# A change to a kernel

A Trainium2 kernel in raw Bass. Each change is traced through the code before it is run; then its result is given, and at the end why.

## The inputs

From the reference program:

~~~python
kernel_name = 'mk_vit_tower_cls_d2_tok_img1024_r4_8c9fb9'
~~~

The reference program's inputs, by name, type and shape:

~~~text
x: float32 [64, 3, 96, 96]
cls_tok: float32 [1, 1, 256]
L0_tok_W: float32 [256, 768]
L0_tok_b: float32 [256]
L0_tok_cls_token: float32 [1, 1, 256]
L0_tok_pos_embedding: float32 [1, 37, 256]
L0_attn_Wq: float32 [256, 256]
L0_attn_Wk: float32 [256, 256]
L0_attn_Wv: float32 [256, 256]
L0_attn_Wo: float32 [256, 256]
L0_ffn_Wr: float32 [256, 8]
L0_ffn_br: float32 [8]
L0_ffn_W1: float32 [8, 256, 1024]
L0_ffn_b1: float32 [8, 1024]
L0_ffn_W2: float32 [8, 1024, 256]
L0_ffn_b2: float32 [8, 256]
L1_attn_Wq: float32 [256, 256]
L1_attn_Wk: float32 [256, 256]
L1_attn_Wv: float32 [256, 256]
L1_attn_Wgamma: float32 [256, 16]
L1_attn_Wf: float32 [256, 16]
L1_attn_Wg1: float32 [256, 16]
L1_attn_Wg2: float32 [16, 256]
L1_attn_Wo: float32 [256, 256]
L1_attn_norm_w: float32 [256]
L1_ffn_W1: float32 [1024, 256]
L1_ffn_b1: float32 [1024]
L1_ffn_W2: float32 [256, 1024]
L1_ffn_b2: float32 [256]
~~~

## The kernel

This version passes the check below. Parts that the changes do not touch are left out, as marked.

~~~python
from contextlib import ExitStack, contextmanager
from itertools import count
import numpy as np
import concourse.bass as bass
from concourse import mybir
F32 = mybir.dt.float32
F32R = mybir.dt.float32r
BF16 = mybir.dt.bfloat16
ALU = mybir.AluOpType
ACT = mybir.ActivationFunctionType
AX = mybir.AxisListType
P = 128
IMAGES = 64
SEQ = 38
PATCHES = SEQ - 2
D = 256
HALVES = D // P
HEADS = 16
PAIRS = HEADS // 2
HPH = HEADS // HALVES
PPH = PAIRS // HALVES
HD = D // HEADS
PAD = 64
TOKENS = IMAGES * SEQ
TAIL = 16
QUAD = 2 * HD
TILES = TOKENS // P
CHUNKS = 8
CB = IMAGES // CHUNKS
CT = CB * SEQ
CP = CB * PATCHES
IP = CB // 2
KP = 768 // P
EXPERTS = 8
FF = 1024
FB = FF // P
MT = 4
EPS = 1e-5
# ... lines 39 to 42 left out
def stage(nc, *names):
    with ExitStack() as own:
# ... lines 45 to 50 left out
        for first, last in zip(firsts, lasts):
            nc.sync.sem_clear(range(first, last + 1))
        nc.all_engine_barrier()
def spread(ap, axis, n):
    wide = ap.unsqueeze(axis)
    shape = list(wide.shape)
    shape[axis] = n
# ... lines 58 to 138 stand in the diff
        def _(act):
            for raw, hi, lo in pairs:
                nc.scalar.activation(hi, raw, ACT.Copy).then_inc(hi_ready, 1)
        @block.vector
        def _(dve):
            for n, (raw, hi, lo) in enumerate(pairs):
                dve.wait_ge(hi_ready, n + 1)
                nc.vector.tensor_tensor(lo, raw, hi.bitcast(F32), ALU.subtract).then_inc(lo_ready, 1)
# ... lines 147 to 150 left out
        self.nc, self.bank, self.ident = nc, bank, ident
        self.RES, self.BN, self.MV, self.STD, self.XN = RES, BN, MV, STD, XN
        self.xh, self.xl = XH[:, :, 0:TOKENS], XL[:, :, 0:TOKENS]
        self.wh, self.wl, self.eps = wh, wl, eps
        self.product_banks, self.turn_banks = product_banks, turn_banks
        self.product, self.summed, self.bn_ready, self.mv_ready = product, summed, bn_ready, mv_ready
        self.std_ready, self.inv_ready, self.normed, self.turned = std_ready, inv_ready, normed, turned
        self.hi_ready, self.lo_ready = hi_ready, lo_ready
# ... lines 159 to 166 left out
        ts = slice(t * P, (t + 1) * P)
        passes = [x for k in range(HALVES) for x in split_products(
            self.xh[:, k, ts], self.xl[:, k, ts], self.wh[:, k, :], self.wl[:, k, :])]
        for n, (left, right) in enumerate(passes):
            mm = self.nc.tensor.matmul(self.sum_bank(t), left, right, start=(n == 0), stop=(n == len(passes) - 1))
        mm.then_inc(self.product, 1)
    def turn(self, pe, t):
        ring = len(self.turn_banks)
        pe.wait_ge(self.normed, t + 1)
        if t >= ring:
            pe.wait_ge(self.lo_ready, t - ring + 1)
        for m in range(HALVES):
            turn = self.nc.tensor.transpose(self.turn_bank(t)[:, m * P:(m + 1) * P],
                                            self.XN[:, t % 4, m * P:(m + 1) * P], self.ident[:, :])
        turn.then_inc(self.turned, 1)
# ... lines 182 to 204 left out
    def high(self, act, t):
        act.wait_ge(self.turned, t + 1)
        self.nc.scalar.activation(self.xh[:, :, t * P:(t + 1) * P],
                                  self.turn_bank(t).rearrange("p (m t) -> p m t", m=HALVES),
                                  ACT.Copy).then_inc(self.hi_ready, 1)
    def low(self, dve, t):
        dve.wait_ge(self.hi_ready, t + 1)
        ts = slice(t * P, (t + 1) * P)
        self.nc.vector.tensor_tensor(self.xl[:, :, ts], self.turn_bank(t).rearrange("p (m t) -> p m t", m=HALVES),
                                     self.xh[:, :, ts].bitcast(F32), ALU.subtract).then_inc(self.lo_ready, 1)
TURN_SEMAPHORES = ("product", "sum", "bn", "mv", "std", "inv", "normed", "turned", "x_hi", "x_lo")
def add_product_and_stats(nc, bank, RES, BN, MV, OH, OL, wh, wl, name, pool_work=None):
# ... lines 217 to 222 left out
            def _(pool):
                pool_work(pool, side)
# ... lines 225 to 248 left out
def build_tower(nc, ins, out):
    with ExitStack() as whole:
        numbers = count()
        def sb(ctx, name, shape, dt=F32, side="left"):
            name = f"{name}_{next(numbers)}"
            return ctx.enter_context(nc.sbuf_tensor(name, shape, dt, side=side))
        psum = whole.enter_context(nc.psum_tensor("bank", [P, 8, 512], F32))
        bank = [psum[:, i, :] for i in range(8)]
        RES = sb(whole, "residual", [P, TILES, D])
        XH = sb(whole, "x_hi", [P, HALVES, TOKENS], F32R)
        XL = sb(whole, "x_lo", [P, HALVES, TOKENS], F32R)
        BN = sb(whole, "bn", [P, TILES, 6])
        MV = sb(whole, "mean_var", [P, TILES, 2])
        STD = sb(whole, "std", [P, 3, TILES])
        XN = sb(whole, "normed_tiles", [P, 4, D])
        ident = sb(whole, "ident", [P, P])
        identb = sb(whole, "ident_bf16", [P, P], BF16)
        hmask = sb(whole, "head_mask", [P, HPH])
# ... lines 267 to 284 left out
        wh = sb(ctx, "tok_wh", [P, KP, D], F32R)
        wl = sb(ctx, "tok_wl", [P, KP, D], F32R)
# ... lines 287 to 291 left out
        raw = sb(ctx, "att_w", [P, 6, HALVES, D])
        ET = sb(ctx, "tokens_t", [P, HALVES, TOKENS])
        splits = [(raw[:, n], att["wh"][:, n], att["wl"][:, n]) for n in range(5)] + [(raw[:, 5], att["woh"][:], att["wol"][:])]
# ... lines 295 to 356 left out
                def turn(t):
                    pe.wait_ge(normed, t + 1)
                    if t >= 3:
                        pe.wait_ge(lo_ready, t - 2)
                    for m in range(HALVES):
                        turn = nc.tensor.transpose(bank[5 + t % 3][:, m * P:(m + 1) * P],
                                                   XN[:, t % 4, m * P:(m + 1) * P], ident[:, :])
                    turn.then_inc(turned, 1)
# ... lines 365 to 392 left out
                def high(t):
                    act.wait_ge(turned, t + 1)
                    nc.scalar.activation(XH[:, :, t * P:(t + 1) * P],
                                         bank[5 + t % 3][:, 0:D].rearrange("p (m t) -> p m t", m=HALVES),
                                         ACT.Copy).then_inc(hi_ready, 1)
# ... lines 398 to 442 left out
                def low(t):
                    dve.wait_ge(hi_ready, t + 1)
                    ts = slice(t * P, (t + 1) * P)
                    nc.vector.tensor_tensor(XL[:, :, ts], bank[5 + t % 3][:, 0:D].rearrange("p (m t) -> p m t", m=HALVES),
                                            XH[:, :, ts].bitcast(F32), ALU.subtract).then_inc(lo_ready, 1)
# ... lines 448 to 476 left out
                        nc.vector.tensor_reduce(att["emask"][:, :], hmask[:, :].rearrange("p (g e) -> p e g", e=2), AX.X,
                                                ALU.add).then_inc(pairs, 1)
# ... lines 479 to 523 left out
    Q, QS, K, KS, V = range(5)
    wh, wl, cos, sin, causal = b["wh"], b["wl"], b["cos"], b["sin"], b["causal"]
# ... lines 526 to 654 left out
            def keys_in_pair(k):
                dve.wait_ge(roped, IP * k + 4)
                for e in range(2):
                    nc.vector.tensor_scalar(KX[k % 2][:, 1, :, e, :], KT[:, 1], emask[:, e:e + 1], None,
                                            ALU.mult).then_inc(k_wide_1, 1)
# ... lines 660 to 736 left out
            def keys_in_pair(k):
                act.wait_ge(roped, IP * k + 2)
                for e in range(2):
                    nc.scalar.activation(KX[k % 2][:, 0, :, e, :], KT[:, 0], ACT.Copy,
                                         scale=emask[:, e:e + 1]).then_inc(k_wide_0, 1)
# ... lines 742 to 788 left out
def mixture(nc, sb, bank, ins, RES, BN, MV, STD, XN, XH, XL, ident, woh, wol):
    with ExitStack() as ctx:
# ... lines 791 to 815 left out
        spans = [range(t, min(t + MT, TILES)) for t in range(0, TILES, MT)]
        SP = len(spans)
        columns = [slice(s[0] * P, (s[-1] + 1) * P) for s in spans]
        steps = [(x, c) for x in range(EXPERTS) for c in range(SP)]
# ... lines 820 to 1120 left out
GATE_PARTS = (slice(0, HD), slice(32, 32 + HD), slice(64, 64 + HD))
GATE_ROWS = 64 + HD
def last_layer(nc, sb, psum, bank, ins, RES, BN, MV, STD, XN, XH, XL, xh_c, xl_c, ident, identb, hmask, out):
    Q, K, O = range(3)
    with ExitStack() as ctx:
        identr = sb(ctx, "ident_r", [P, P], F32R)
        wh = sb(ctx, "delta_wh", [P, 3, HALVES, D], F32R)
        wl = sb(ctx, "delta_wl", [P, 3, HALVES, D], F32R)
        wvfh = sb(ctx, "delta_wvfh", [P, HALVES, KINDS], F32R)
        wvfl = sb(ctx, "delta_wvfl", [P, HALVES, KINDS], F32R)
        wgh = sb(ctx, "delta_wgh", [P, HALVES, HD], F32R)
        wgl = sb(ctx, "delta_wgl", [P, HALVES, HD], F32R)
        wg2 = sb(ctx, "delta_wg2", [HD, D])
        same = sb(ctx, "same_head", [P, P])
        after = sb(ctx, "after", [P, P], F32R)
        here = sb(ctx, "from_here", [P, SEQ])
        free_row = sb(ctx, "free_row", [P, 4])
        emask = sb(ctx, "in_pair", [P, 2])
# ... lines 1139 to 1185 stand in the diff
        b2 = sb(ctx, "ffn_b2", [P, D])
        with ExitStack() as own:
# ... lines 1188 to 1204 left out
GROUPS = (range(0, LEAD), range(LEAD, 14), range(14, TILES))
def output_tail(nc, bank, ins, RES, BN, MV, STD, XN, XH, XL, ident, identr, G1, wg2s, woh, wol,
                w1, w2, b1, b2, up, down, ones, S, flat, tern, Y, shift, eps, late, emask, xh_c, xl_c):
    y = CHUNKS - 1
    VH, RX, OW, TS, GZ = (late[n] for n in ("VH1", "RX", "OW", "TS", "GZ"))
    pa_y = late["PA1"][:].rearrange("p i g x t -> p (i g) x t")
    vh_y = VH[:].rearrange("p i g d -> p (i g) d")
    scale = GZ[:, y % 3].rearrange("p i g -> p (i g)")
# ... lines 1213 to 1223 left out
        def cols(t):
            return slice(t * P, (t + 1) * P)
        def group(t):
            return next(n for n, g in enumerate(GROUPS) if t in g)
        def two_halves(tile):
            return tile.rearrange("p (m t) -> p m t", m=HALVES)
# ... lines 1230 to 1244 left out
        def _(sp):
            for dst, src in ((w1, "ffn_w1"), (w2, "ffn_w2"), (b1, "ffn_b1"), (b2, "ffn_b2")):
                sp.dma_start(dst[:], ins[src]).then_inc(loaded, 16)
            sp.wait_ge(loaded, 64)
# ... lines 1249 to 1598 left out
HALF = SEQ // 2
HB = 32
LANES = IP * HEADS
DECAYS = 4
KINDS = D + 2 * HEADS
# ... lines 1604 to 1606 left out
        "PA1": sb(ctx, "qk_and_ak1", [P, IP, HEADS, 2, SEQ], side="right"),
# ... lines 1608 to 1613 left out
def delta_buffers(sb, ctx, XN, late):
    spare = XN[:].rearrange("p t d -> p (t d)")
    products = 2 * (HALF - 1) * (HALF - 1)
    return {
# ... lines 1618 to 1631 left out
        "DS": sb(ctx, "decay", [P, DECAYS, HPH, SEQ]),
# ... lines 1633 to 1646 stand in the diff
        return PA[z % 2].rearrange("p i g x t -> p (i g) x t")
# ... lines 1648 to 1668 left out
    def lanes(j):
        return slice(j * LANES // 2, (j + 1) * LANES // 2)
    with stage(nc, "dproj", "sig", "silu", "k_sq", "k_n2", "k_max", "k_log", "k_inv",
               "k_unit", "in_pair", "dv_proj", "dv_sig", "dv_out", "z_parts", "z_act", "lf_whole", "lf_hi", "lf_lo",
               "scale_ready", "steps_ready", "d_log", "d_exp",
# ... lines 1674 to 1687 stand in the diff
                first = nxt == 0
# ... lines 1689 to 1694 stand in the diff
                        pe.wait_ge(t_back, 3 * z)
# ... lines 1696 to 1701 left out
                    for i, (left, right) in enumerate(passes):
                        mm = nc.tensor.matmul(bank[6 + n % 2][:, 0:CT], left, right,
                                              start=(i == 0), stop=(i == len(passes) - 1))
                    mm.then_inc(proj, 1)
# ... lines 1706 to 1711 stand in the diff
                                     start=True, stop=True).then_inc(k_n2, 1)
                def values(p):
                    if c is None:
                        return
                    if p == 0:
                        pe.wait_ge(in_hi, HALVES * (c + 1))
# ... lines 1718 to 1723 stand in the diff
                        pair(SH, p, k), pair(SL, p, k), wvfh[:, k, :], wvfl[:, k, :])]
                    for i, (left, right) in enumerate(passes):
                        mm = nc.tensor.matmul(bank[VALUE_BANKS[p]][:, 0:KINDS], left, right,
# ... lines 1727 to 1741 left out
                def score(p):
# ... lines 1743 to 1753 left out
                    for m in range(HALVES):
                        for e in range(2):
                            ts = slice((2 * m + e) * 2 * SEQ, (2 * m + e + 1) * 2 * SEQ)
                            for s in range(2):
                                for g in range(PPH):
                                    rows = slice(g * QUAD, (g + 1) * QUAD)
                                    mm = nc.tensor.matmul(psum[half(s), g, ts], KX[rows, m, 2 * p + s, e, :],
# ... lines 1761 to 1773 stand in the diff
                    if z is None:
# ... lines 1775 to 1845 left out
                def output(j):
# ... lines 1847 to 1853 left out
                    for p in (2 * j, 2 * j + 1):
                        for m in range(HALVES):
                            for s in range(2):
                                for g in range(PPH):
                                    lane = p * HEADS + m * HPH + 2 * g
                                    mm = nc.tensor.matmul(
# ... lines 1860 to 1881 stand in the diff
                second_half(1)
# ... lines 1883 to 1902 left out
        def _(act):
            def part(c, nxt, z, y):
# ... lines 1905 to 1926 left out
                def sigmoid(n):
                    if nxt is None:
                        return
                    act.wait_ge(proj, 4 * nxt + n + 1)
                    if 4 * nxt + n >= 2:
                        act.wait_ge(silu, 4 * nxt + n - 1)
                    nc.scalar.activation(SQ[:, n % 2], bank[6 + n % 2][:, 0:CT], ACT.Sigmoid).then_inc(sig, 1)
                def inverse_norms():
# ... lines 1935 to 1939 left out
                    for m in range(HALVES):
                        act.wait_ge(k_log, HALVES * nxt + m + 1)
                        nc.scalar.activation(NK[:, m, :], NK[:, m, :], ACT.Exp, scale=-0.5).then_inc(k_inv, 1)
                def decay(b):
# ... lines 1944 to 1946 left out
                    if CB * c + b >= DECAYS:
# ... lines 1948 to 1959 stand in the diff
                        return
                    n = len(T_BATCHES[k])
                    act.wait_ge(t_out, 3 * z + k + 1)
                    nc.scalar.activation(
                        TS[:, 0:LANES * HALF].rearrange("p (l t) -> p t l", t=HALF)[:, T_BATCHES[k][0]:T_BATCHES[k][-1] + 1],
                        bank[6 + k % 2][:, 0:n * LANES].rearrange("p (t l) -> p t l", t=n), ACT.Copy).then_inc(t_back, 1)
# ... lines 1966 to 1971 left out
                def solution(j):
# ... lines 1973 to 1975 left out
                    nc.scalar.activation(solved(y)[:, j * LANES // 4:(j + 1) * LANES // 4, :],
                                         bank[j][:, :].rearrange("p (l d) -> p l d", d=2 * HD), ACT.Copy).then_inc(u2_back, 1)
                def padded(m):
                    if nxt is None:
                        return
# ... lines 1981 to 1987 stand in the diff
                                         by_half(images(xl_c[:, m, nxt, :].bitcast(F32))), ACT.Copy).then_inc(in_lo, 1)
                def odd_out(j, s):
# ... lines 1990 to 1994 left out
                    nc.scalar.activation(OW[:, j, s], own_and_other(j, s)[:, :, :, 1], ACT.Copy,
                                         scale=emask[:, 1:2]).then_inc(o_odd, 1)
                def high_out(j, s):
                    if y is None:
# ... lines 1999 to 2004 stand in the diff
                forget_logs()
                nc.scalar.preload_act_table_set("sigmoid_and_others")
# ... lines 2007 to 2012 left out
                sigmoid(1)
                sigmoid_values(3)
                padded(0)
# ... lines 2016 to 2023 stand in the diff
# ... lines 2024 to 2042 left out
        def _(dve):
            def part(c, nxt, z, y):
# ... lines 2045 to 2084 left out
                def silu_of(n):
                    if nxt is None:
                        return
                    tensor, m = jobs[n]
                    dve.wait_ge(sig, 4 * nxt + n + 1)
                    nc.vector.tensor_tensor(buffers["QK"][nxt % 2][:, m, :, 0 if tensor == Q else 1, :],
                                            images(bank[6 + n % 2][:, 0:CT]), images(SQ[:, n % 2]),
                                            ALU.mult).then_inc(silu, 1)
# ... lines 2093 to 2098 left out
                def bounded(m):
                    if nxt is None:
                        return
                    dve.wait_ge(k_n2, HALVES * nxt + m + 1)
                    nc.vector.tensor_scalar(NK[:, m, :], bank[6 + m][:, 0:CT], 1e-24, None, ALU.max).then_inc(k_max, 1)
                def unit_key(m):
                    if nxt is None:
                        return
                    dve.wait_ge(k_inv, HALVES * nxt + m + 1)
                    nc.vector.tensor_tensor(buffers["QK"][nxt % 2][:, m, :, 1, :], buffers["QK"][nxt % 2][:, m, :, 1, :], images(NK[:, m, :]),
                                            ALU.mult).then_inc(k_unit, 1)
# ... lines 2110 to 2134 left out
                def whole_out(j, s):
# ... lines 2136 to 2138 left out
                    nc.vector.scalar_tensor_tensor(
                        out=OW[:, j, s], in0=own_and_other(j, s)[:, :, :, 0], scalar=emask[:, 0:1], in1=OW[:, j, s],
                        op0=ALU.mult, op1=ALU.add).then_inc(o_whole, 1)
                def low_out(j, s):
                    if y is None:
                        return
# ... lines 2145 to 2163 stand in the diff
                    dve.wait_ge(zeroed, 1)
                    for s in range(2):
                        nc.vector.tensor_scalar(
                            after[half(s), half(s)].rearrange("p (h s) -> p h s", h=2)[:, :, 0:HALF],
                            here[half(s), :].rearrange("p (h s) -> p h s", h=2), -1.0, 1.0,
                            ALU.mult, ALU.add).then_inc(masks, 1)
                    dve.wait_ge(masks, 1)
                    for s in range(2):
                        nc.vector.tensor_scalar(
                            after[half(s), half(1 - s)].rearrange("p (h s) -> p h s", h=2)[:, :, 0:HALF],
                            here[half(s), :].rearrange("p (h s) -> p h s", h=2), 1.0, free_row[half(s), 2:3],
# ... lines 2175 to 2181 stand in the diff
                log_forget()
                silu_of(0)
# ... lines 2184 to 2191 left out
                silu_of(2)
# ... lines 2193 to 2199 stand in the diff
                bounded(0)
# ... lines 2201 to 2223 left out
        def _(pool):
            def part(c, nxt, z, y):
# ... lines 2226 to 2236 left out
                def steps(b):
# ... lines 2238 to 2246 left out
                    nc.gpsimd.tensor_tensor(MS[:, b % 2], spread(LF[:, :, b // 2, heads].bitcast(F32), 3, SEQ),
                                            spread(spread(here[:, :], 1, HPH), 1, 2), ALU.mult).then_inc(steps_ready, 1)
                def square(m):
                    if nxt is None:
                        return
# ... lines 2252 to 2261 stand in the diff
                    pool.wait_ge(zeroed, 6)
# ... lines 2263 to 2277 stand in the diff
                    for i, ts in enumerate(spans):
                        pool.wait_ge(g1_out, i + 1)
# ... lines 2280 to 2285 stand in the diff
                part(*roles(k))
def ternary_ffn(nc, sb, bank, RES, XH, XL, out, w1t, w2t, b1, b2):
    with ExitStack() as ctx:
# ... lines 2289 to 2291 left out
        steps = [range(t, min(t + MT, TILES)) for t in range(0, TILES, MT)]
# ... lines 2293 to 2324 left out
            def _(act):
                for c, st in enumerate(steps):
                    n = len(st) * P
                    for f in range(FB):
                        i = FB * c + f
                        act.wait_ge(up_ready, i + 1)
                        if i >= 4:
                            act.wait_ge(h_lo, i - 3)
                        nc.scalar.activation(H[:, i % 4, 0:n], bank[i % 4][:, 0:n], ACT.Gelu,
                                             bias=b1[:, f:f + 1]).then_inc(acted, 1)
# ... lines 2335 to 2357 left out
            def _(pool):
                for t in range(TILES):
                    nc.gpsimd.tensor_tensor(RES[:, t, :], RES[:, t, :], b2[:, :], ALU.add).then_inc(biased, 1)
            @block.sync
            def _(sp):
                for t in range(TILES):
                    sp.wait_ge(out_ready, t + 1)
                    sp.dma_start(out[t * P:(t + 1) * P, :], RES[:, t, :]).then_inc(stored, 16)
                sp.wait_ge(stored, 16 * TILES)
# ... lines 2367 to 2378 left out
    same = (part[:, None] // PAD) == (col[None, :] // PAD)
# ... lines 2380 to 2396 left out
    def cols(a):
        return a.reshape(-1, P).T
# ... lines 2399 to 2401 left out
    first = np.concatenate([v["cls_tok"].reshape(1, D), v["L0_tok_cls_token"].reshape(1, D),
                            np.repeat(v["L0_tok_b"].reshape(1, D), PATCHES, 0)], 0)
# ... lines 2404 to 2434 left out
    for n, src in (("ident_bf16", "ident"), ("causal", "causal"), ("past", "past")):
        arrays[n] = arrays[src].astype(mybir.dt.np(BF16))
    nc = bacc.Bacc("TRN2", target_bir_lowering=False, num_devices=1)
    ins = {n: nc.dram_tensor(f"in_{n}", a.shape, mybir.dt.from_np(a.dtype), kind="ExternalInput").ap()
           for n, a in arrays.items()}
# ... lines 2440 to 2443 left out
~~~

## The check

Each version is built for the chip and then run in the instruction-level simulator with its race detector on. The run must end, and the outputs must be finite and agree with the reference within bounds. A version can fail by a data race, a semaphore race, a deadlock, NaN or inf, wrong values, a read of memory that it has not written, or a refusal by the build. The simulator fills memory that was never written with NaN and refuses most reads of bytes that still belong to an earlier tile.

## Change 1, to the kernel above

~~~diff
--- before.py
+++ after.py
@@ -58,81 +58,6 @@
     return wide.broadcast_to(shape)
 def split_products(hi_l, lo_l, hi_r, lo_r):
     return ((hi_l, hi_r), (hi_l, lo_r), (lo_l, hi_r))
-def layer_norm_turn(nc, bank, RES, STD, MV, XN, XH, XL, ident, name, loads=(), splits=(),
-                    prepare=None, pool_first=None, pool_work=None):
-    xh = XH[:, :, 0:TOKENS]
-    xl = XL[:, :, 0:TOKENS]
-    first = TILES - len(splits) - 5
-    with stage(nc, name + "_var", name + "_std", name + "_inv", name + "_normed", name + "_turned",
-               name + "_hi", name + "_lo", name + "_loaded", name + "_prepared",
-               name + "_w_hi", name + "_w_lo") as (
-            block, var_ready, std_ready, inv_ready, normed, turned, hi_ready, lo_ready,
-            loaded, prepared, w_hi, w_lo):
-        if loads:
-            @block.sync
-            def _(sp):
-                for dst, src in loads:
-                    sp.dma_start(dst, src).then_inc(loaded, 16)
-                sp.wait_ge(loaded, 16 * len(loads))
-        if splits or pool_work:
-            @block.gpsimd
-            def _(pool):
-                if pool_first:
-                    pool_first(w_lo)
-                for n, (raw, hi, lo) in enumerate(splits):
-                    pool.wait_ge(w_hi, n + 1)
-                    nc.gpsimd.tensor_tensor(lo, raw, hi.bitcast(F32), ALU.subtract).then_inc(w_lo, 1)
-                if pool_work:
-                    pool_work(pool, w_lo)
-        @block.vector
-        def _(dve):
-            nc.vector.tensor_scalar(STD[:, 0, :], MV[:, :, 1], EPS, None, ALU.add).then_inc(var_ready, 1)
-            dve.wait_ge(std_ready, 1)
-            nc.vector.reciprocal(STD[:, 2, :], STD[:, 1, :]).then_inc(inv_ready, 1)
-            dve.wait_ge(inv_ready, 1)
-            def low_part(t):
-                dve.wait_ge(hi_ready, t + 1)
-                nc.vector.tensor_tensor(
-                    xl[:, :, t * P:(t + 1) * P], bank[t % 4][:, 0:D].rearrange("p (m t) -> p m t", m=HALVES),
-                    xh[:, :, t * P:(t + 1) * P].bitcast(F32), ALU.subtract).then_inc(lo_ready, 1)
-            for t in range(TILES):
-                if prepare and t == first - 1:
-                    dve.wait_ge(loaded, 16 * len(loads))
-                    prepare[0](prepared)
-                if t >= 4:
-                    dve.wait_ge(turned, t - 3)
-                nc.vector.tensor_scalar(XN[:, t % 4, :], RES[:, t, :], MV[:, t, 0:1], STD[:, 2, t:t + 1],
-                                        ALU.subtract, ALU.mult).then_inc(normed, 1)
-                if t >= 2:
-                    low_part(t - 2)
-            low_part(TILES - 2)
-            low_part(TILES - 1)
-        @block.scalar
-        def _(act):
-            act.wait_ge(var_ready, 1)
-            nc.scalar.activation(STD[:, 1, :], STD[:, 0, :], ACT.Sqrt).then_inc(std_ready, 1)
-            for t in range(TILES):
-                act.wait_ge(turned, t + 1)
-                nc.scalar.activation(xh[:, :, t * P:(t + 1) * P],
-                                     bank[t % 4][:, 0:D].rearrange("p (m t) -> p m t", m=HALVES),
-                                     ACT.Copy).then_inc(hi_ready, 1)
-                if t == first and splits:
-                    act.wait_ge(loaded, 16 * len(loads))
-                    if prepare:
-                        act.wait_ge(prepared, prepare[1])
-                if 0 <= t - first < len(splits):
-                    raw, hi, lo = splits[t - first]
-                    nc.scalar.activation(hi, raw, ACT.Copy).then_inc(w_hi, 1)
-        @block.tensor
-        def _(pe):
-            for t in range(TILES):
-                pe.wait_ge(normed, t + 1)
-                if t >= 4:
-                    pe.wait_ge(lo_ready, t - 3)
-                for m in range(HALVES):
-                    turn = nc.tensor.transpose(bank[t % 4][:, m * P:(m + 1) * P],
-                                               XN[:, t % 4, m * P:(m + 1) * P], ident[:, :])
-                turn.then_inc(turned, 1)
 def split_weights(nc, name, pairs):
     with stage(nc, name + "_hi", name + "_lo") as (block, hi_ready, lo_ready):
         @block.scalar
@@ -1139,47 +1064,30 @@
         G1 = sb(ctx, "gate_low", [GATE_ROWS, TOKENS], F32R)
         wg2s = sb(ctx, "delta_wg2_parts", [GATE_ROWS, D], F32R)
         nw = sb(ctx, "norm_w", [P, HALVES])
-        with ExitStack() as raw:
-            w = sb(raw, "delta_w", [P, 5, HALVES, D])
-            wvf = sb(raw, "delta_wvf", [P, HALVES, KINDS])
-            wg = sb(raw, "delta_wg1", [P, HALVES, HD])
-            def norm_into_output(scaled):
-                for m in range(HALVES):
-                    nc.vector.tensor_scalar(w[:, 4, m, :], w[:, 4, m, :], nw[:, m:m + 1], None,
-                                            ALU.mult).then_inc(scaled, 1)
-                nc.vector.tensor_copy(wvf[:, :, D + HEADS:KINDS],
-                                      w[:, 2].rearrange("p k (g d) -> p k g d", d=HD)[:, :, :, 0]).then_inc(scaled, 1)
-                nc.vector.tensor_copy(identr[:, :], ident[:, :]).then_inc(scaled, 1)
-                nc.vector.tensor_reduce(emask[:, :], hmask[:, :].rearrange("p (g e) -> p e g", e=2), AX.X,
-                                        ALU.add).then_inc(scaled, 1)
-            blocks = [(slice(HB * r, HB * r + HALF), slice(PAD * (r // 2) + HALF * (r % 2),
-                                                           PAD * (r // 2) + HALF * (r % 2) + HALF)) for r in range(4)]
-            free = [(slice(HB * r + HALF, HB * (r + 1)), slice((HB - HALF) * r + 1, (HB - HALF) * (r + 1) + 1))
-                    for r in range(4)]
-            def zero_gate(done):
-                nc.gpsimd.memset(G1[:].bitcast(F32), 0.0).then_inc(done, 1)
-                nc.gpsimd.memset(wg2s[:].bitcast(F32), 0.0).then_inc(done, 1)
-            layer_norm_turn(nc, bank, RES, STD, MV, XN, XH, XL, ident, "ln2",
-                            prepare=(norm_into_output, 5), pool_first=zero_gate,
-                            loads=[(wvf[:, :, 0:D + HEADS], ins["delta_wvf"])]
-                            + [(dst[:], ins[src]) for dst, src in (
-                                (w, "delta_w"), (wg, "delta_wg1"), (wg2, "delta_wg2"),
-                                (nw, "norm_w"), (same, "same_head"))]
-                            + [(here[dst, :], ins["from_here"][src, :]) for dst, src in blocks]
-                            + [(here[dst, :], ins["after"][src, 0:SEQ]) for dst, src in free]
-                            + [(free_row[dst, 0:2], ins["from_here"][SEQ:SEQ + HALF, SEQ - 2:SEQ])
-                               for dst, src in blocks]
-                            + [(free_row[dst, 0:2], ins["from_here"][0:HB - HALF, SEQ - 2:SEQ]) for dst, src in free],
-                            splits=[(wg[:], wgh[:], wgl[:]), (wvf[:], wvfh[:], wvfl[:])]
-                            + [(w[:, n], wh[:, i], wl[:, i]) for i, n in enumerate((0, 1, 4))])
         solved = ctx.enter_context(ExitStack())
         late = solve_buffers(sb, solved)
+        raw = late["PA1"][:].rearrange("p i g x t -> p (i g x t)")
+        ends = [0, 5 * HALVES * D, 5 * HALVES * D + HALVES * KINDS, 5 * HALVES * D + HALVES * KINDS + HALVES * HD]
+        w = raw[:, ends[0]:ends[1]].rearrange("p (n k d) -> p n k d", n=5, k=HALVES)
+        wvf = raw[:, ends[1]:ends[2]].rearrange("p (k d) -> p k d", k=HALVES)
+        wg = raw[:, ends[2]:ends[3]].rearrange("p (k d) -> p k d", k=HALVES)
+        blocks = [(slice(HB * r, HB * r + HALF), slice(PAD * (r // 2) + HALF * (r % 2),
+                                                       PAD * (r // 2) + HALF * (r % 2) + HALF)) for r in range(4)]
+        free = [(slice(HB * r + HALF, HB * (r + 1)), slice((HB - HALF) * r + 1, (HB - HALF) * (r + 1) + 1))
+                for r in range(4)]
+        loads = ([(wg, ins["delta_wg1"]), (wvf[:, :, 0:D + HEADS], ins["delta_wvf"]), (w[:, 2:5], ins["delta_w"][:, 2:5]),
+                  (nw[:], ins["norm_w"]), (same[:], ins["same_head"]), (wg2[:], ins["delta_wg2"])]
+                 + [(here[dst, :], ins["from_here"][src, :]) for dst, src in blocks]
+                 + [(here[dst, :], ins["after"][src, 0:SEQ]) for dst, src in free]
+                 + [(free_row[dst, 0:2], ins["from_here"][SEQ:SEQ + HALF, SEQ - 2:SEQ]) for dst, src in blocks]
+                 + [(free_row[dst, 0:2], ins["from_here"][0:HB - HALF, SEQ - 2:SEQ]) for dst, src in free])
         with ExitStack() as inner:
             b = delta_buffers(sb, inner, XN, late)
             b.update(wh=wh, wl=wl, wvfh=wvfh, wvfl=wvfl, same=same, after=after, here=here, free_row=free_row, emask=emask,
                      ident=ident, XH=XH, XL=XL, xh_c=xh_c, xl_c=xl_c,
-                     wgh=wgh, wgl=wgl, G1=G1, wg2=wg2, wg2s=wg2s)
-            delta_layer(nc, psum, bank, b, CHUNKS + 2)
+                     wgh=wgh, wgl=wgl, G1=G1, wg2=wg2, wg2s=wg2s, w=w, wvf=wvf, wg=wg, nw=nw, identr=identr, hmask=hmask,
+                     RES=RES, MV=MV, STD=STD, XN=XN)
+            delta_layer(nc, psum, bank, b, CHUNKS + 2, (w[:, 0:2], ins["delta_w"][:, 0:2]), loads)
         w1t = sb(ctx, "w1_ternary", [P, HALVES, FF], F32R)
         w2t = sb(ctx, "w2_ternary", [P, FB, D], F32R)
         b1 = sb(ctx, "ffn_b1", [P, FB])
@@ -1633,14 +1541,18 @@
         "AS": sb(ctx, "a_rows", [P, 2, HALF, HALF]),
         "TT": sb(ctx, "inverse", [P, 2, HB, HALF]),
     }
-def delta_layer(nc, psum, bank, buffers, stages):
+def delta_layer(nc, psum, bank, buffers, stages, first_load, loads):
     Q, K, O = range(3)
     (PA, VH, SH, SL, KQ, SQ, KX, SV, GZ, LF, RX, PD, LZ, MS, DS, AS, TT, OW, TS) = (buffers[n] for n in (
         "PA", "VH", "SH", "SL", "KQ", "SQ", "KX", "SV", "GZ", "LF", "RX", "PD", "LZ", "MS", "DS", "AS", "TT", "OW", "TS"))
     (wh, wl, wvfh, wvfl, same, after, here, free_row, emask, ident, XH, XL, xh_c, xl_c) = (buffers[n] for n in (
         "wh", "wl", "wvfh", "wvfl", "same", "after", "here", "free_row", "emask", "ident", "XH", "XL", "xh_c", "xl_c"))
     wgh, wgl, G1, wg2, wg2s = (buffers[n] for n in ("wgh", "wgl", "G1", "wg2", "wg2s"))
+    w, wvf, wg, nw, identr, hmask, RES, MV, STD, XN = (buffers[n] for n in (
+        "w", "wvf", "wg", "nw", "identr", "hmask", "RES", "MV", "STD", "XN"))
     NK = KQ
+    splits = [(w[:, K], wh[:, K], wl[:, K]), (w[:, Q], wh[:, Q], wl[:, Q]), (wg, wgh[:], wgl[:]),
+              (wvf, wvfh[:], wvfl[:]), (w[:, 4], wh[:, O], wl[:, O])]
     spans = [slice(t, min(t + 512, TOKENS)) for t in range(0, TOKENS, 512)]
     jobs = ((K, 0), (K, 1), (Q, 0), (Q, 1))
     def lane_rows(z):
@@ -1674,14 +1586,29 @@
                "dscores", "pa_ready", "a_in", "scale_in", "a_taken", "t_mult", "t_solved", "t_out", "t_back",
                "u1_done", "u1_back", "r_done", "r_scaled", "rx_ready", "u2_done", "u2_back", "in_hi",
                "in_lo", "do_done", "do_odd", "do_whole", "do_hi", "do_lo",
-               "g1", "g1_out", "g1_again", "g1_lo", "wg2_hi", "wg2_lo", "masks", "zeroed") as (
+               "g1", "g1_out", "g1_again", "g1_lo", "wg2_hi", "wg2_lo", "masks", "zeroed",
+               "var", "std", "inv", "normed_even", "normed_odd", "turned", "x_hi", "x_lo", "qk_loaded", "loaded", "prepared",
+               "w_hi", "w_lo", "gate_zero") as (
             block, proj, sig, silu, k_sq, k_n2, k_max, k_log, k_inv,
             k_unit, in_pair, v_proj, v_sig, v_out, z_parts, z_act, lf_whole, lf_hi, lf_lo,
             scale_ready, steps_ready, d_log, d_exp,
             dscores, pa_ready, a_in, scale_in, a_taken, t_mult, t_solved, t_out, t_back,
             u1_done, u1_back, r_done, r_scaled, rx_ready, u2_done, u2_back, in_hi,
             in_lo, o_done, o_odd, o_whole, o_hi, o_lo,
-            g1_ready, g1_out, g1_again, g1_lo, wg2_hi, wg2_lo, masks, zeroed):
+            g1_ready, g1_out, g1_again, g1_lo, wg2_hi, wg2_lo, masks, zeroed,
+            var_ready, std_ready, inv_ready, normed_even, normed_odd, turned, x_hi, x_lo, qk_loaded, loaded, prepared,
+            w_hi, w_lo, gate_zero):
+        def cols(t):
+            return slice(t * P, (t + 1) * P)
+        def two_halves(tile):
+            return tile[:, 0:D].rearrange("p (m t) -> p m t", m=HALVES)
+        @block.sync
+        def _(sp):
+            sp.dma_start(first_load[0], first_load[1]).then_inc(qk_loaded, 16)
+            for dst, src in loads:
+                sp.dma_start(dst, src).then_inc(loaded, 16)
+            sp.wait_ge(qk_loaded, 16)
+            sp.wait_ge(loaded, 16 * len(loads))
         @block.tensor
         def _(pe):
             def part(c, nxt, z, y):
@@ -1689,6 +1616,9 @@
                 def project(n):
                     if nxt is None:
                         return
+                    if first and n % 2 == 0:
+                        pe.wait_ge(x_lo, -(-CT // P))
+                        pe.wait_ge(w_lo, n // 2 + 1)
                     if n == 0 and nxt >= 1:
                         pe.wait_ge(k_max, HALVES * nxt)
                     if n == 0 and z:
@@ -1706,6 +1636,8 @@
                 def key_norm(m):
                     if nxt is None:
                         return
+                    if first:
+                        pe.wait_ge(loaded, 16 * len(loads))
                     pe.wait_ge(k_sq, HALVES * nxt + m + 1)
                     pe.wait_ge(silu, 4 * nxt + m + 3)
                     nc.tensor.matmul(bank[6 + m][:, 0:CT], same[:, :], KQ[:, m, :],
@@ -1718,6 +1650,7 @@
                         pe.wait_ge(in_lo, HALVES * (c + 1))
                         if c == 0:
                             pe.wait_ge(g1_lo, len(spans))
+                            pe.wait_ge(w_lo, 4)
                         else:
                             pe.wait_ge(d_exp, CB * c)
                     passes = [x for k in range(HALVES) for x in split_products(
@@ -1761,13 +1694,26 @@
                                                           buffers["QK"][c % 2][rows, m, 2 * p + s].rearrange("p x t -> p (x t)"),
                                                           start=True, stop=True)
                     mm.then_inc(dscores, 1)
+                def turn(t):
+                    pe.wait_ge(normed_odd if t % 2 else normed_even, t // 2 + 1)
+                    if t >= 4:
+                        pe.wait_ge(x_lo, t - 3)
+                    for m in range(HALVES):
+                        mm = nc.tensor.transpose(bank[t % 4][:, m * P:(m + 1) * P], XN[:, t % 4, m * P:(m + 1) * P],
+                                                 ident[:, :])
+                    mm.then_inc(turned, 1)
+                def turns(*ts):
+                    for t in ts:
+                        turn(t)
                 def low_part(i):
-                    if not first:
-                        return
+                    pe.wait_ge(x_lo, min(4 * i + 4, TILES))
+                    pe.wait_ge(w_lo, 3)
+                    if i >= 2:
+                        pe.wait_ge(g1_lo, i - 1)
                     passes = [x for k in range(HALVES) for x in split_products(
                         wgh[:, k, :], wgl[:, k, :], XH[:, k, spans[i]], XL[:, k, spans[i]])]
                     for n, (left, right) in enumerate(passes):
-                        mm = nc.tensor.matmul(bank[i][0:HD, 0:spans[i].stop - spans[i].start], left, right,
+                        mm = nc.tensor.matmul(bank[4 + i % 2][0:HD, 0:spans[i].stop - spans[i].start], left, right,
                                               start=(n == 0), stop=(n == len(passes) - 1))
                     mm.then_inc(g1_ready, 1)
                 def a_rows():
@@ -1860,22 +1806,36 @@
                                         own_and_other(j, s)[32 * g:32 * g + 32, m, p % 2], solved(y)[half(s), lane // 2, :],
                                         lane_rows(y)[half(s), lane:lane + 2, 0, :], start=True, stop=True)
                     mm.then_inc(o_done, 1)
+                if first:
+                    turns(*range(8))
+                    project(0)
+                    turns(8, 9)
+                    project(1)
+                    turns(10, 11)
+                    low_part(0)
+                    project(2)
+                    turns(12, 13)
+                    low_part(1)
+                    project(3)
+                    turns(14, 15)
+                    low_part(2)
+                    turns(16, 17, 18)
+                    key_norm(0)
+                    low_part(3)
+                    key_norm(1)
+                    low_part(4)
+                    return
                 a_rows()
                 for p in range(IP):
                     values(p)
-                low_part(0)
-                low_part(1)
                 first_half(0)
                 project(0)
                 first_half(1)
                 project(1)
-                low_part(2)
                 remainder(0)
                 project(2)
-                low_part(3)
                 remainder(1)
                 project(3)
-                low_part(4)
                 second_half(0)
                 decay(0)
                 key_norm(0)
@@ -1948,12 +1908,30 @@
                         act.wait_ge(pa_ready, 2 * (CB * c + b - DECAYS + 1))
                     nc.scalar.activation(DS[:, b % DECAYS].rearrange("p g t -> p (g t)"),
                                          bank[4 + b % 2][:, 0:CT], ACT.Exp).then_inc(d_exp, 1)
+                def norm(t):
+                    act.wait_ge(inv_ready, 2)
+                    if t >= 4:
+                        act.wait_ge(turned, t - 3)
+                    nc.scalar.activation(XN[:, t % 4, :], RES[:, t, :], ACT.Identity, bias=STD[:, 1, t:t + 1],
+                                         scale=STD[:, 2, t:t + 1]).then_inc(normed_odd, 1)
+                def high(*ts):
+                    for t in ts:
+                        act.wait_ge(turned, t + 1)
+                        nc.scalar.activation(XH[:, :, cols(t)], two_halves(bank[t % 4]), ACT.Copy).then_inc(x_hi, 1)
+                def split(n):
+                    if n < 2:
+                        act.wait_ge(qk_loaded, 16)
+                    elif n == 2:
+                        act.wait_ge(loaded, 16 * len(loads))
+                    else:
+                        act.wait_ge(prepared, 5)
+                    nc.scalar.activation(splits[n][1], splits[n][0], ACT.Copy).then_inc(w_hi, 1)
                 def low_high(i):
-                    if not first:
-                        return
                     ts = spans[i]
+                    if i == 0:
+                        act.wait_ge(gate_zero, 1)
                     act.wait_ge(g1_ready, i + 1)
-                    nc.scalar.activation(G1[GATE_PARTS[0], ts], bank[i][0:HD, 0:ts.stop - ts.start],
+                    nc.scalar.activation(G1[GATE_PARTS[0], ts], bank[4 + i % 2][0:HD, 0:ts.stop - ts.start],
                                          ACT.Copy).then_inc(g1_out, 1)
                 def inverse_back(k):
                     if z is None:
@@ -1981,7 +1959,8 @@
                     if c is not None:
                         act.wait_ge(v_proj, IP * (c + 1))
                     if first:
-                        act.wait_ge(zeroed, 4)
+                        act.wait_ge(zeroed, 3)
+                        act.wait_ge(x_lo, -(-CT // P))
                     nc.scalar.activation(by_half(SH[:, m])[:, :, :, 0:HALF],
                                          by_half(images(xh_c[:, m, nxt, :].bitcast(F32))), ACT.Copy).then_inc(in_hi, 1)
                     nc.scalar.activation(by_half(SL[:, m])[:, :, :, 0:HALF],
@@ -1999,6 +1978,44 @@
                         return
                     act.wait_ge(o_whole, 4 * y + 2 * j + s + 1)
                     nc.scalar.activation(out_view(xh_c, y, j, s), OW[:, j, s], ACT.Copy).then_inc(o_hi, 1)
+                if first:
+                    act.wait_ge(var_ready, 1)
+                    nc.scalar.activation(STD[:, 1, :], STD[:, 0, :], ACT.Sqrt).then_inc(std_ready, 1)
+                    norm(1)
+                    for t in (3, 5, 7):
+                        norm(t)
+                        high(t - 3, t - 2)
+                    split(0)
+                    split(1)
+                    norm(9)
+                    high(6, 7)
+                    nc.scalar.preload_act_table_set("sigmoid_and_others")
+                    sigmoid(0)
+                    norm(11)
+                    high(8, 9)
+                    split(2)
+                    sigmoid(1)
+                    norm(13)
+                    high(10, 11)
+                    split(3)
+                    low_high(0)
+                    norm(15)
+                    high(12, 13)
+                    sigmoid(2)
+                    padded(0)
+                    low_high(1)
+                    norm(17)
+                    high(14, 15)
+                    sigmoid(3)
+                    padded(1)
+                    high(16, 17, 18)
+                    split(4)
+                    low_high(2)
+                    nc.scalar.preload_act_table_set("natural_log_exp_and_others")
+                    inverse_norms()
+                    low_high(3)
+                    low_high(4)
+                    return
                 nc.scalar.preload_act_table_set("natural_log_exp_and_others")
                 for p in range(IP):
                     forget_parts(p)
@@ -2016,8 +2033,6 @@
                 sigmoid(2)
                 padded(1)
                 sigmoid(3)
-                for i in range(len(spans)):
-                    low_high(i)
                 nc.scalar.preload_act_table_set("natural_log_exp_and_others")
                 solution(0)
                 decay(0)
@@ -2145,19 +2160,37 @@
                     dve.wait_ge(o_hi, 4 * y + 2 * j + s + 1)
                     nc.vector.tensor_tensor(out_view(xl_c, y, j, s), OW[:, j, s], out_view(xh_c, y, j, s).bitcast(F32),
                                             ALU.subtract).then_inc(o_lo, 1)
-                def gate_parts():
-                    if not first:
-                        return
+                def norm(t):
+                    dve.wait_ge(inv_ready, 2)
+                    if t >= 4:
+                        dve.wait_ge(turned, t - 3)
+                    nc.vector.tensor_scalar(XN[:, t % 4, :], RES[:, t, :], STD[:, 2, t:t + 1], STD[:, 1, t:t + 1],
+                                            ALU.mult, ALU.add).then_inc(normed_even, 1)
+                def low(*ts):
+                    for t in ts:
+                        dve.wait_ge(x_hi, t + 1)
+                        nc.vector.tensor_tensor(XL[:, :, cols(t)], two_halves(bank[t % 4]),
+                                                XH[:, :, cols(t)].bitcast(F32), ALU.subtract).then_inc(x_lo, 1)
+                def prepare():
+                    dve.wait_ge(loaded, 16 * len(loads))
+                    nc.vector.tensor_copy(wvf[:, :, D + HEADS:KINDS],
+                                          w[:, 2].rearrange("p k (g d) -> p k g d", d=HD)[:, :, :, 0]).then_inc(prepared, 1)
+                    for m in range(HALVES):
+                        nc.vector.tensor_scalar(w[:, 4, m, :], w[:, 4, m, :], nw[:, m:m + 1], None,
+                                                ALU.mult).then_inc(prepared, 1)
+                    nc.vector.tensor_copy(identr[:, :], ident[:, :]).then_inc(prepared, 1)
+                    nc.vector.tensor_reduce(emask[:, :], hmask[:, :].rearrange("p (g e) -> p e g", e=2), AX.X,
+                                            ALU.add).then_inc(prepared, 1)
+                def gate_weights():
                     dve.wait_ge(wg2_hi, 1)
                     nc.vector.tensor_tensor(wg2s[GATE_PARTS[1], :], wg2[:, :],
                                             wg2s[GATE_PARTS[0], :].bitcast(F32), ALU.subtract).then_inc(wg2_lo, 1)
-                    for i, ts in enumerate(spans):
-                        dve.wait_ge(g1_out, i + 1)
-                        nc.vector.tensor_tensor(G1[GATE_PARTS[2], ts], bank[i][0:HD, 0:ts.stop - ts.start],
-                                                G1[GATE_PARTS[0], ts].bitcast(F32), ALU.subtract).then_inc(g1_lo, 1)
+                def gate_part(i):
+                    ts = spans[i]
+                    dve.wait_ge(g1_out, i + 1)
+                    nc.vector.tensor_tensor(G1[GATE_PARTS[2], ts], bank[4 + i % 2][0:HD, 0:ts.stop - ts.start],
+                                            G1[GATE_PARTS[0], ts].bitcast(F32), ALU.subtract).then_inc(g1_lo, 1)
                 def decay_masks():
-                    if not first:
-                        return
                     nc.vector.tensor_scalar(free_row[:, 2:3], free_row[:, 0:1], -1.0, None, ALU.mult).then_inc(masks, 1)
                     nc.vector.tensor_scalar(free_row[:, 3:4], free_row[:, 0:1], PAST, 1.0, ALU.mult,
                                             ALU.add).then_inc(masks, 1)
@@ -2175,7 +2208,46 @@
                             ALU.subtract, ALU.mult).then_inc(masks, 1)
                     dve.wait_ge(masks, 6)
                     nc.vector.tensor_scalar(here[:, :], here[:, :], free_row[:, 3:4], None, ALU.mult).then_inc(masks, 1)
-                decay_masks()
+                if first:
+                    nc.vector.tensor_scalar(STD[:, 0, :], MV[:, :, 1], EPS, None, ALU.add).then_inc(var_ready, 1)
+                    dve.wait_ge(std_ready, 1)
+                    nc.vector.reciprocal(STD[:, 2, :], STD[:, 1, :]).then_inc(inv_ready, 1)
+                    dve.wait_ge(inv_ready, 1)
+                    nc.vector.scalar_tensor_tensor(out=STD[:, 1, :], in0=MV[:, :, 0], scalar=-1.0, in1=STD[:, 2, :],
+                                                   op0=ALU.mult, op1=ALU.mult).then_inc(inv_ready, 1)
+                    norm(0)
+                    norm(2)
+                    low(0)
+                    for t in (4, 6, 8):
+                        norm(t)
+                        low(t - 3, t - 2)
+                    prepare()
+                    silu_of(0)
+                    norm(10)
+                    low(7, 8)
+                    silu_of(1)
+                    norm(12)
+                    low(9, 10)
+                    gate_part(0)
+                    norm(14)
+                    low(11, 12)
+                    silu_of(2)
+                    gate_part(1)
+                    norm(16)
+                    low(13, 14)
+                    silu_of(3)
+                    norm(18)
+                    low(15, 16, 17, 18)
+                    bounded(0)
+                    gate_part(2)
+                    bounded(1)
+                    decay_masks()
+                    unit_key(0)
+                    unit_key(1)
+                    gate_part(3)
+                    gate_part(4)
+                    gate_weights()
+                    return
                 a_out()
                 for t in range(1, 9):
                     inverse_row(t)
@@ -2193,7 +2265,6 @@
                 inverse_row(12)
                 with_values(1)
                 silu_of(3)
-                gate_parts()
                 step_scale()
                 for t in range(13, 16):
                     inverse_row(t)
@@ -2252,10 +2323,22 @@
                     pool.wait_ge(silu, 4 * nxt + m + 1)
                     key = buffers["QK"][nxt % 2][:, m, :, 1, :]
                     nc.gpsimd.tensor_tensor(images(KQ[:, m, :]), key, key, ALU.mult).then_inc(k_sq, 1)
+                def low(n):
+                    pool.wait_ge(w_hi, n + 1)
+                    nc.gpsimd.tensor_tensor(splits[n][2], splits[n][0], splits[n][1].bitcast(F32),
+                                            ALU.subtract).then_inc(w_lo, 1)
                 if first:
                     nc.gpsimd.memset(after[:].bitcast(F32), 0.0).then_inc(zeroed, 1)
                     nc.gpsimd.memset(SH[:].bitcast(F32), 0.0).then_inc(zeroed, 1)
                     nc.gpsimd.memset(SL[:].bitcast(F32), 0.0).then_inc(zeroed, 1)
+                    low(0)
+                    low(1)
+                    nc.gpsimd.memset(G1[:].bitcast(F32), 0.0).then_inc(gate_zero, 1)
+                    nc.gpsimd.memset(wg2s[:].bitcast(F32), 0.0).then_inc(gate_zero, 1)
+                    low(2)
+                    square(0)
+                    low(3)
+                    square(1)
                     nc.gpsimd.memset(TT[:, :, :, :], 0.0).then_inc(zeroed, 1)
                     nc.gpsimd.memset(TS[:, LANES * HALF:], 0.0).then_inc(zeroed, 1)
                     nc.gpsimd.memset(KX[:], 0.0).then_inc(zeroed, 1)
@@ -2263,15 +2346,9 @@
                     for h in range(2):
                         nc.gpsimd.memset(TT[:, h].rearrange("p c s -> p (c s)")[:, 0:HALF * HALF:HALF + 1],
                                          1.0).then_inc(zeroed, 1)
-                for m in range(HALVES):
-                    for e in range(2):
-                        keys_in_pair(m, e)
-                steps(0)
-                steps(1)
-                square(0)
-                square(1)
-                if first:
-                    pool.wait_ge(k_sq, HALVES)
+                    low(4)
+                    pool.wait_ge(gate_zero, 2)
+                    pool.wait_ge(loaded, 16 * len(loads))
                     for n, part in enumerate((0, 2)):
                         nc.gpsimd.tensor_copy(wg2s[GATE_PARTS[part], :], wg2[:, :]).then_inc(wg2_hi, 1)
                         pool.wait_ge(wg2_hi, n + 1)
@@ -2280,6 +2357,14 @@
                         nc.gpsimd.tensor_copy(G1[GATE_PARTS[1], ts], G1[GATE_PARTS[0], ts].bitcast(F32)
                                               ).then_inc(g1_again, 1)
                         pool.wait_ge(g1_again, i + 1)
+                    return
+                for m in range(HALVES):
+                    for e in range(2):
+                        keys_in_pair(m, e)
+                steps(0)
+                steps(1)
+                square(0)
+                square(1)
                 for b in range(2, CB):
                     steps(b)
             for k in range(stages):
~~~

### Trace

**Step 1. Hunks in order.**
- `layer_norm_turn` is removed; it owned its own semaphores and barrier and used banks 0-3.
- `last_layer`: the scoped `w`, `wvf` and `wg` become views of `late["PA1"]`. `loads` is built there, and `delta_layer` gets more operands.
- `delta_layer` head: `splits` is reordered to K, Q, wg, wvf, O. Fourteen semaphores and a sync block are new.
- PE: `project`, `key_norm` and `values` gain waits. `turn` uses banks 0-3, `low_part` moves to banks 4/5, and stage 0 gets its own sequence ending in `return`.
- ACT: `norm`, `high` and `split` are new, `low_high` uses banks 4/5, `padded` waits `zeroed` 3 and `x_lo` 3, and stage 0 has its own sequence.
- DVE: `norm`, `low`, `prepare`, `gate_weights` and `gate_part` are new, with a stage 0 sequence.
- Pool: `low(n)`, `gate_zero` and a reordered stage 0 with `return`.

**Step 2. Do the views fit in PA1?** `[P, IP, HEADS, 2, SEQ]` is 4*16*2*38 = 4864 floats. The views need 2560 + 2*288 + 2*16 = 3168. They fit. Both stacks already lived together in the delta layer, so the peak does not grow. `KINDS` is 288: the load fills columns 0:272 and `prepare` copies 2x16 values into 272:288.

**Step 3. Is PA1 overwritten while weights are still read?** The last readers are ACT `split(4)` and Pool `low(4)`. Pool issues `low(4)` before the first `wg2_hi` copy. Could that copy's completion precede `low(4)` on some core? Each Q7 core takes its instructions in order and completion needs all eight, so `wg2_hi` 1 covers `low(4)`, which itself waits `w_hi` 5. DVE waits `wg2_hi` 1 in `gate_weights` before stage 1. PA1's own use needs a later chunk's scores, hence DVE work after that point. Closed even if QK[1] sat in PA1.

**Step 4. Loads.** `qk_loaded` counts one DMA, waited at 16. `loaded` counts 6+4*4 = 22 DMAs and every wait asks for the full 352, so no partial count is trusted. Readers: `split(2)` waits it directly; `split(3)` and `split(4)` wait `prepared` 5, and `prepare` issues 1+2+1+1 = 5 increments after waiting `loaded`. `key_norm` waits it for `same`, Pool waits it for `wg2`, and `decay_masks` follows `prepare` on DVE.

**Step 5. Statistics.** DVE writes STD 0, ACT writes STD 1 by Sqrt, and DVE writes the reciprocal to STD 2 and waits `inv_ready` 1. It then writes -mean*inv over STD 1. The old STD 1 has been read, since `inv_ready` 1 is the reciprocal's completion. Both `norm`s wait `inv_ready` 2. ACT's scale*x+bias and DVE's mult/add give the same (x-mean)*inv. All starts are partition 0, and the two pointer scalars share fp32.

**Step 6. XN slots and banks 0-3.** Tile 4 (DVE) waits `turned` 1, so tile 0 has left slot 0; tile 17 (ACT) waits `turned` 14, covering tile 13. `turn(t)` waits the right parity at t//2+1: t=7 wants `normed_odd` 4 (tiles 1,3,5,7), and t=18 wants `normed_even` 10 (0..18). Each counter has one engine behind it, so no mixed increments arise. Bank t%4 waits `x_lo` t-3, and `low` follows `high` through `x_hi`, so the bank is never shared at once.

**Step 7. Does another buffer live in XN?** `spare` gives XN to `delta_buffers`. The lines that use it are left out. `products` is 648 floats, which suggests the inverse rows' scratch, unused in stage 0. If SQ or KQ were there, stage 0 would corrupt tiles. The printed lines do not settle this.

**Step 8. Projection.** `x_lo` 3 covers 384 columns against CT = 304. `w_lo` 1 is K and `w_lo` 2 is Q, matching `jobs` and n//2+1. `values` waits `w_lo` 4, which is wvf. The gate's `low_part` waits `w_lo` 3, which is wg. Indices 0, 1 and 4 map to `wh` 0, 1, 2 as before.

**Step 9. Banks 4/5.** `low_part(2)` waits `g1_lo` 1, which frees bank 4; `low_part(4)` waits 3. Tile need is min(4i+4, 19), with the last span 384 wide. `low_high(0)` waits `gate_zero` 1 for the G1 memset; DVE and Pool writes to other G1 parts follow `g1_out`. In stage 1 `values` waits `g1_lo` 5, after which DVE's reads of banks 0-5 are done.

**Step 10. Can the four orders deadlock?**
- T0-T7 need `norm` up to 7 and `x_lo` 4. ACT issues norm 7 before `high(4, 5)`, and DVE gives low 3 after norm 6. P0 needs `split(0)`, after high 5 (T5). Free.
- `silu_of(0)` needs sigmoid 0 and P0, both before T8. T8 needs norm 8 and low 4, done before `prepare`; T9 needs norm 9 and low 5.
- DVE low 8 needs high 8, which needs T8 and norm 11 (`turned` 8). `low(9, 10)` needs T10: norm 10 and low 6, done. T11: norm 11, low 7.
- `gate_part(0)` needs `low_high(0)`, L0, and Pool `low(2)` after `split(2)`. Pool `square(0)` comes later. Free.
- T12/T13 need norm 12/13 and low 8/9, available before low 12 needs high 12. L1 follows and feeds `gate_part(1)`.
- T14/T15 need norm 14/15 and low 10/11. Sigmoid 3 follows high 15, and `silu_of(3)` precedes norm 18. T18 needs norm 18 and low 14.
- Tail: KN0, L3 (`g1_lo` 2), KN1 (Pool `square(1)` after `low(3)`, with `split(3)` done), and L4 needs `gate_part(2)`, which needs `low_high(2)` before `inverse_norms`. DVE's order bounded 0, gate 2, bounded 1 matches; `unit_key` then needs `k_inv`, and gates 3 and 4 need `low_high` 3 and 4 after it. No cycle.

**Step 11. `zeroed` 4 became 3.** The first three increments are `after`, SH and SL, all of what `padded` needs. The extra memset of TT was not read there. `x_lo` 3 covers the XL chunk.

**Step 12. Ordering lost with the ln2 barrier.** `emask` is written in `prepare`. Stage 1 `keys_in_pair` on Pool needs unit keys from DVE, issued later than `prepare`; its wait is left out. `gate_weights` now comes after `gate_part(4)`, so `g1_lo` no longer implies `wg2_lo`. PE `decay(0)` follows stage 1 `project(3)`; in that stage DVE's silus come after `gate_weights`. The `project` wait on `silu` is left out, but ordering by one of those or by `wg2_lo` is likely. Stage 1 chunks of XH/XL follow PE's `x_lo` 19.

**Step 13. Operands and tables.** Pool touches only SBUF. Identity sits in every set, and `preload_act_table_set` comes before the sigmoids and before the logs. PSUM writes from DVE or ACT are absent. About 75 semaphores in the stage stay below the 256 on the core, of which some are reserved.

**Step 14. Weighing.** No fault was found. The riskiest new access is the raw weights in PA1, closed by `dve.wait_ge(wg2_hi, 1)` behind `low(4)`. Residual doubt lies in the unseen use of `spare` and in the hidden waits of stage 1. The forecast is that the version passes.

Verdict before the run: it passes the check (chance of passing: 80 in 100).

### Result

The version passed the check.

## Why change 1 passed

A near version failed with a semaphore race:

~~~text
SemaphoreRace: PE (I-14644) waits for semaphore $254 normed >= 1, which can be met by DVE (I-21675) (incremented it to 1) and also by Activation (I-20763) (incremented it to 3), Activation (I-20765) (incremented it to 4): on hardware the wait may pass after either.
~~~

From that version to this one (the hunks that bear on the fault; one other is left out):

~~~diff
--- before.py
+++ after.py
@@ -1588,5 +1588,5 @@
                "in_lo", "do_done", "do_odd", "do_whole", "do_hi", "do_lo",
                "g1", "g1_out", "g1_again", "g1_lo", "wg2_hi", "wg2_lo", "masks", "zeroed",
-               "var", "std", "inv", "shift", "normed", "turned", "x_hi", "x_lo", "qk_loaded", "loaded", "prepared",
+               "var", "std", "inv", "normed_even", "normed_odd", "turned", "x_hi", "x_lo", "qk_loaded", "loaded", "prepared",
                "w_hi", "w_lo", "gate_zero") as (
             block, proj, sig, silu, k_sq, k_n2, k_max, k_log, k_inv,
@@ -1597,5 +1597,5 @@
             in_lo, o_done, o_odd, o_whole, o_hi, o_lo,
             g1_ready, g1_out, g1_again, g1_lo, wg2_hi, wg2_lo, masks, zeroed,
-            var_ready, std_ready, inv_ready, shift_ready, normed, turned, x_hi, x_lo, qk_loaded, loaded, prepared,
+            var_ready, std_ready, inv_ready, normed_even, normed_odd, turned, x_hi, x_lo, qk_loaded, loaded, prepared,
             w_hi, w_lo, gate_zero):
         def cols(t):
@@ -1696,5 +1696,5 @@
                     mm.then_inc(dscores, 1)
                 def turn(t):
-                    pe.wait_ge(normed, t + 1)
+                    pe.wait_ge(normed_odd if t % 2 else normed_even, t // 2 + 1)
                     if t >= 4:
                         pe.wait_ge(x_lo, t - 3)
@@ -1910,9 +1910,9 @@
                                          bank[4 + b % 2][:, 0:CT], ACT.Exp).then_inc(d_exp, 1)
                 def norm(t):
-                    act.wait_ge(shift_ready, 1)
+                    act.wait_ge(inv_ready, 2)
                     if t >= 4:
                         act.wait_ge(turned, t - 3)
                     nc.scalar.activation(XN[:, t % 4, :], RES[:, t, :], ACT.Identity, bias=STD[:, 1, t:t + 1],
-                                         scale=STD[:, 2, t:t + 1]).then_inc(normed, 1)
+                                         scale=STD[:, 2, t:t + 1]).then_inc(normed_odd, 1)
                 def high(*ts):
                     for t in ts:
@@ -2162,9 +2162,9 @@
                                             ALU.subtract).then_inc(o_lo, 1)
                 def norm(t):
-                    dve.wait_ge(shift_ready, 1)
+                    dve.wait_ge(inv_ready, 2)
                     if t >= 4:
                         dve.wait_ge(turned, t - 3)
                     nc.vector.tensor_scalar(XN[:, t % 4, :], RES[:, t, :], STD[:, 2, t:t + 1], STD[:, 1, t:t + 1],
-                                            ALU.mult, ALU.add).then_inc(normed, 1)
+                                            ALU.mult, ALU.add).then_inc(normed_even, 1)
                 def low(*ts):
                     for t in ts:
~~~

The easiest place to break is tile normalisation shared by two engines. DVE writes even tiles and Activation writes odd tiles of `XN[:, t % 4, :]`, and PE transposes them in tile order. The line that keeps this right is `pe.wait_ge(normed_odd if t % 2 else normed_even, t // 2 + 1)`. DVE alone increments `normed_even` and Activation alone `normed_odd`, so a count names exactly which tiles are done: tile 0 needs even 1, tile 7 needs odd 4 (tiles 1, 3, 5, 7), tile 18 needs even 10.

The near version used one `normed` for both engines and waited `t + 1`. Its message names `normed >= 1`, which DVE could meet by incrementing to 1, or Activation by later increments. Tile 1 finished by Activation could release PE for tile 0 before DVE had written slot 0. The message says that on hardware the wait may pass after either; the rule that follows, where every increment is 1 as on `normed`, is that an increment which a wait does not count must be ordered after the wait or after the increments that it counts.

The near version's separate `shift_ready` was folded into `inv_ready`, reaching 2. Both increments come from DVE, and `dve.wait_ge(inv_ready, 1)` separates them, so the fold adds no such race.

Slot reuse is held by `turned, t - 3` on both engines, and bank reuse by `x_lo, t - 3` on PE. How the near version would behave on a chip: not run.

The trace in hindsight. The forecast was right. Step 6 decided it: "Each counter has one engine behind it" is the property that the near version lacked.

Step 13 is false in "About 75 semaphores": the stage lists 53 old names plus 14 new ones, 67, still below the 256 on the core, of which some are reserved.

Steps 7 and 12 rested on left-out lines, namely the users of `spare` and the waits in Pool's `keys_in_pair` and in PE's `project` ahead of `decay(0)`; "is likely" in step 12 is a guess. The pass settles for the simulator that no reported race or overwrite arises from either, without showing which line closes them.

To carry over. When work on one buffer ring is divided between two engines, check that every increment which a consumer wait does not count is ordered after the wait or after the increments that it counts. One counter per engine, raised only by that engine's compute instructions as here, gives that; then recompute the threshold from that engine's share of the tiles.
